# A change to a kernel

A Trainium2 kernel in raw Bass. Each change is traced through the code before it is run; then its result is given, and at the end why.

## The inputs

The reference program's inputs, by name, type and shape:

~~~text
x: float32 [32, 32, 256]
itok_B_1_198: int32 [32]
itok_Bx257_0_4111: int32 [32, 257]
itok_B_37_3939: int32 [32]
L0_cond_weights: float32 [200, 32, 32]
L1_cond_Wq: float32 [256, 256]
L1_cond_Wk: float32 [128, 256]
L1_cond_Wv: float32 [128, 256]
L1_cond_Wo: float32 [256, 256]
L1_cond_q_norm_scale: float32 [32]
L1_cond_k_norm_scale: float32 [32]
L1_cond_k_blocks: float32 [4112, 4, 16, 32]
L1_cond_v_blocks: float32 [4112, 4, 16, 32]
~~~

## The kernel

This version passes the check below. Parts that the changes do not touch are left out, as marked.

~~~python
from contextlib import ExitStack
import numpy as np
import concourse.bass as bass
from concourse import mybir
P = 128
B, C, T = 32, 32, 256
S = 200
H, G, HD = 8, 4, 32
H2 = H // G
BLOCK, WINDOW, NBLK = 16, 128, 257
NPHYS = 16 * NBLK
THETA, EPS = 10000.0, 1e-06
SCALE = 256.0 ** -0.5
QB = P // C
NQ = B // QB
ROWS = B * C
QUAD = 32
MS = WINDOW // BLOCK
EN = 3
NE = EN * B
KEYS = (MS + EN) * BLOCK
TAIL = EN * BLOCK
BH = P // MS
UNITS = B // 2
HALF = 4
KV = 2 * G * HD
BROW = BLOCK * KV
BIG = 8192.0
MASKED = 1e30
PI = float(np.float32(np.pi))
INV_2PI = float(np.float32(1 / (2 * np.pi)))
MAGIC = 1.5 * 2.0 ** 23
# ... lines 33 to 36 left out
ALU = mybir.AluOpType
ACT = mybir.ActivationFunctionType
X = mybir.AxisListType.X
def two_pi_parts():
    parts, rest = [], 2 * np.pi
    for _ in range(2):
        scale = 2.0 ** (11 - np.floor(np.log2(rest)))
        part = np.floor(rest * scale) / scale
        parts.append(float(part))
        rest -= part
    return parts + [float(np.float32(rest))]
CONST_COLS = {
# ... lines 49 to 69 left out
SPREAD_COLS = 3 * P
FIRST_CONSTS = 9
SECOND_CONSTS = 14
def const_slices():
    out, at = {}, 0
    for name, n in CONST_COLS.items():
        out[name] = slice(at, at + n)
        at += n
    return out, at
# ... lines 79 to 108 left out
def mask_constants():
    return np.zeros((1, 1), np.float32), np.zeros((1, 1), np.float32)
def build(nc, x, cond, kv_len, tables_len, cond_w, w_qkv, w_o, q_scale, k_scale, kv_rows,
# ... lines 112 to 114 left out
    tail_image = nc.dram_tensor("tail_image", (NE, BROW), F32, kind="Internal").ap()
    with ExitStack() as ctx:
        def sb(name, shape, dt=F32):
            return ctx.enter_context(nc.sbuf_tensor(name, shape, dt))
        def sem(name):
            return ctx.enter_context(nc.semaphore(name))
        cst = sb("cst", [P, width - SPREAD_COLS])
        at_cst = {name: slice(w.start - SPREAD_COLS, w.stop - SPREAD_COLS) for name, w in where.items()}
        def const(name, rows=slice(0, P)):
            return cst[rows, at_cst[name]]
        ident = const("ident")
# ... lines 126 to 141 left out
        KVt = sb("KVt", [P, BROW])
# ... lines 143 to 151 left out
        kvr_f = sb("kvr_f", [P, 2, B])
        from_b = sb("from_b", [P, B, EN], F16)
        key_b = sb("key_b", [P, B, EN], F16)
        entry_diag = sb("entry_diag", [NE, NE])
        entry_b = sb("entry_b", [P, NE])
# ... lines 157 to 159 left out
        idx_rep = sb("idx_rep", [P, 3], I32)
        row_pick = sb("row_pick", [NE, 2, NQ * EN])
        own_sel = sb("own_sel", [P, 2, NQ, EN])
        own = sb("own", [P, 2, NQ])
        lost = sb("lost", [P, NQ])
        dest_f = sb("dest_f", [P, NQ])
        idx_dest = sb("idx_dest", [P, NQ], I32)
        kvu = sb("kvu", [P, UNITS])
        lo = sb("lo", [P, UNITS])
        hi = sb("hi", [P, UNITS])
        first_key = sb("first_key", [P, UNITS])
        middle = sb("middle", [P, UNITS])
        reach = sb("reach", [P, UNITS])
        mask = sb("mask", [P, UNITS, KEYS], BF16)
        away = mask[:, :, :].bitcast(F16)
        posf = sb("posf", [P, NQ])
# ... lines 176 to 178 left out
        w1p = sb("w1p", [P, 2, HD])
        wneg = sb("wneg", [P, 2, HD // 2])
        cosw = sb("cosw", [P, 2, NQ, HD])
        sinw = sb("sinw", [P, 2, NQ, HD])
        x1 = sb("x1", [P, NQ, T])
        x1T = sb("x1T", [P, NQ, 2, P])
        ssk = sb("ssk", [P, NQ, G])
        ssq = sb("ssq", [P, NQ, H])
        rk1 = sb("rk1", [P, HALF, G, HD])
        rk2 = sb("rk2", [P, HALF, G, HD])
        newkv = sb("newkv", [P, NQ, KV])
        q_cos = x_sb
        q_sin = sb("q_sin", [P, NQ, H * HD])
        q_scale_rows = sb("q_scale_rows", [P, UNITS, G])
        V1 = sb("V1", [P, B, G * HD])
        V2 = sb("V2", [P, B, G * HD])
        KT = sb("KT", [P, B, KEYS])
        QT = sb("QT", [P, B, H2, C])
        Sm = sb("Sm", [P, 2, G, KEYS])
        nmax = sb("nmax", [P, UNITS, G])
        esum = sb("esum", [P, UNITS, G])
        rsum = sb("rsum", [P, UNITS, G])
        Pm = sb("Pm", [P, 3, G, KEYS])
        PT2 = sb("PT2", [P, 2, G, P])
        def reused(t, at, shape):
            flat = t.rearrange("p b h t -> p (b h t)") if len(t.shape) == 4 else t
            n = int(np.prod(shape))
            names = "abc"[:len(shape)]
            return flat[:, at:at + n].rearrange(f"p ({' '.join(names)}) -> p {' '.join(names)}",
                                                **dict(zip(names, shape)))
        PT1 = reused(newkv[:, :, :].rearrange("p j n -> p (j n)"), 0, (2, G, P))
        oT = reused(newkv[:, :, :].rearrange("p j n -> p (j n)"), 2 * G * P, (2, H2, P))
        spread_kv = KT[0:B, 6:9, :].rearrange("p b k -> p (b k)")[:, 0:SPREAD_COLS]
        wsel = KT[0:B, 0:6, :].rearrange("p b k -> p (b k)")[:, 0:C * C]
        turned = KT[0:B, 9:15, :].rearrange("p b k -> p (b k)")[:, 0:C * C].rearrange("c (b d) -> c b d", b=B)
        beats, later = (reused(QT[:, :, :, :], k * NQ * NE // 2, (NQ * NE // 2,)).bitcast(F16).rearrange(
            "p (j n) -> p j n", j=NQ) for k in range(2))
        sqk = reused(Sm[:, :, :, :], 0, (NQ, G, HD))
        sqq = reused(Pm[:, :, :, :], 0, (NQ, H, HD))
        bank = [ctx.enter_context(nc.psum_tensor(f"bank{i}", [P, 512], F32)) for i in range(8)]
        def two_tiles(i):
            return bank[i][:, :].rearrange("p (j n) -> p j n", j=2)
        ps_slots = bank[5][:, 0:3]
        ps_entry = bank[7][:, 0:NE]
        ps_rows = bank[6][:, 0:2 * NQ * EN]
        ps_S = bank[0:4]
        ps_PT1, ps_PT2 = bank[4], bank[5]
        ps_oT = bank[6][:, 0:2 * P]
        ps_y = bank[7][:, 0:T]
        l_kvcol, l_spread, l_kvrow, l_condcol, l_cst1, l_cst2, l_cst3, l_wq, l_wkv, l_wo, l_scale = (
# ... lines 229 to 244 left out
        values_here = [sem(f"values_here{q}") for q in range(NQ)]
# ... lines 246 to 253 left out
        mask_done = sem("mask_done")
        pad_zero = sem("pad_zero")
        diag_done = sem("diag_done")
        entry_ps = sem("entry_ps")
# ... lines 258 to 273 left out
        q_rms_done = sem("q_rms_done")
        q_read = sem("q_read")
        qrow_done = sem("qrow_done")
        x1_ps = sem("x1_ps")
        x1_done = sem("x1_done")
        qt_ps = sem("qt_ps")
        qt_done = sem("qt_done")
        kt_ps = sem("kt_ps")
        kt_act = sem("kt_act")
        kt_dve = sem("kt_dve")
        s_ps = [sem(f"s_ps{g}") for g in range(G)]
        masked_done = sem("masked_done")
        exp_done = sem("exp_done")
        rsum_done = sem("rsum_done")
        norm_done = sem("norm_done")
        pt1_ps = sem("pt1_ps")
        pt2_ps = sem("pt2_ps")
        pt1_done = sem("pt1_done")
        pt2_done = sem("pt2_done")
        ot_ps = sem("ot_ps")
        ot_done = sem("ot_done")
        y_ps = sem("y_ps")
        y_done = sem("y_done")
        y_stored = sem("y_stored")
        def every_partition(row, n):
            return row.rearrange("(a n) -> a n", a=1).to_broadcast([P, n])
        def half(g):
            return slice(HALF * g, HALF * (g + 1))
        wqkv_rows = w_qkv.rearrange("(k p) n -> p k n", p=P)
        table_cells = tables_len.rearrange("b (n a) -> (b n) a", a=1)
        cache_blocks = kv_rows.rearrange("(n o) f -> n (o f)", o=BLOCK)
        image_rows = tail_image.rearrange("n (o f) -> (n o) f", f=KV)
        KT_ACT = (0, 2, 4, 6)
        def copy_keys(copy, n):
            o = BLOCK // 4 * (n % 4)
            if 4 <= n < 8:
                return copy(KT[:, :, WINDOW:].rearrange("p b (e o) -> p b e o", o=BLOCK)[:, :, :, o:o + 4],
                            bank[min(n, 7)][:, 0:4 * NE].rearrange("p (o b e) -> p b e o", o=4, e=EN))
            batches = slice(BH * (n // 8), BH * (n // 8 + 1))
            return copy(KT[:, batches, 0:WINDOW].rearrange("p b (s o) -> p b s o", o=BLOCK)[:, :, :, o:o + 4],
                        bank[min(n, 7)][:, :].rearrange("p (o b s) -> p b s o", o=4, s=MS))
        block = ctx.enter_context(nc.Block())
        @block.sync
        def _(sp):
            x_rows = x.rearrange("(j p) f -> p j f", p=P)
            sp.dma_start(kv_col[:, :], kv_len.rearrange("(b a) -> b a", a=1)).then_inc(l_kvcol, 16)
            sp.dma_start(spread_kv, consts[0:B, where["spread_kv"]]).then_inc(l_spread, 16)
            for g in range(2):
                sp.dma_start(x_sb[:, half(g), :], x_rows[:, half(g), :]).then_inc(l_x[g], 16)
            sp.dma_start(wqkv_sb[:, :, H * HD:], wqkv_rows[:, :, H * HD:]).then_inc(l_wkv, 16)
            sp.dma_start(wqkv_sb[:, :, 0:H * HD], wqkv_rows[:, :, 0:H * HD]).then_inc(l_wq, 16)
            sp.wait_ge(tails_here, 16)
            sp.dma_start(tail_image, KVt[0:NE, :]).then_inc(tails_stored, 16)
            sp.dma_start(wo_sb[:, :, :], w_o.rearrange("(k p) n -> p k n", p=P)).then_inc(l_wo, 16)
            def cells(t):
                return t.rearrange("s (o f) -> s o f", f=KV)[:, :, G * HD:]
            def place_values(q):
                if q == 0:
                    sp.wait_ge(tails_again, 16)
                    sp.wait_ge(pad_zero, 2)
                if q % (NQ // 2) == 0:
                    sp.wait_ge(mains_here[q // (NQ // 2)], 16)
                    sp.wait_ge(mains_again[q // (NQ // 2)], 16)
                for b in range(QB * q, QB * (q + 1)):
                    at = MS * (b % BH)
                    sp.dma_start(V1[:, b, :], cells(KVm[at:at + MS, b // BH, :])).then_inc(values_here[q], 16)
                    sp.dma_start(V2[0:TAIL, b, :], cells(KVt[EN * b:EN * (b + 1), :])).then_inc(values_here[q], 16)
            for q in range(NQ):
                place_values(q)
            out_rows = out.rearrange("(j p) f -> p j f", p=P)
            for q in range(NQ):
                sp.wait_ge(y_done, q + 1)
                sp.dma_start(out_rows[:, q, :], x1[:, q, :]).then_inc(y_stored, 16)
            sp.wait_ge(y_stored, 16 * NQ)
        @block.gpsimd
        def _(pool):
            def pick(i):
                return bass.IndirectOffsetOnAxis(ap=i, axis=0)
            pool.wait_ge(l_condcol, 16)
            pool.indirect_dma_start(wsel[:, :], None, cond_w, pick(cond_col[:, 0:1]),
                                    bounds_check=S - 1, oob_is_err=False).then_inc(wsel_here, 16)
            pool.wait_ge(idx_table_done, 1)
            pool.indirect_dma_start(blk_i[0:NE, 2:3], None, table_cells, pick(idx_table[0:NE, 2:3]),
                                    bounds_check=B * (NBLK + 1) - 1, oob_is_err=False).then_inc(blk_tail_here, 16)
            for h in range(2):
                pool.indirect_dma_start(blk_i[:, h:h + 1], None, table_cells, pick(idx_table[:, h:h + 1]),
                                        bounds_check=B * (NBLK + 1) - 1, oob_is_err=False).then_inc(blk_main_here, 16)
            pool.wait_ge(blk_tail_here, 16)
            pool.indirect_dma_start(KVt[0:NE, :], None, cache_blocks, pick(blk_i[0:NE, 2:3]),
                                    bounds_check=NPHYS - 1, oob_is_err=False).then_inc(tails_here, 16)
            pool.wait_ge(blk_main_here, 32)
            pool.wait_ge(tails_here, 16)
            for h in range(2):
                pool.indirect_dma_start(KVm[:, h, :], None, cache_blocks, pick(blk_i[:, h:h + 1]),
                                        bounds_check=NPHYS - 1, oob_is_err=False).then_inc(mains_here[h], 16)
            pool.wait_ge(idx_dest_done, 1)
            pool.wait_ge(tails_stored, 16)
            for j in range(NQ):
                if j % HALF == 0:
                    pool.wait_ge(newk_done, j // HALF + 1)
                if j % 2 == 0:
                    pool.wait_ge(newv_done, j // 2 + 1)
                pool.indirect_dma_start(image_rows, pick(idx_dest[:, j:j + 1]), newkv[:, j, :], None,
                                        bounds_check=NE * BLOCK - 1, oob_is_err=False).then_inc(new_stored, 16)
            pool.wait_ge(new_stored, 16 * NQ)
            pool.wait_ge(idx_rep_done, 1)
            pool.indirect_dma_start(KVt[0:NE, :], None, tail_image, pick(idx_rep[0:NE, 2:3]),
                                    bounds_check=NE - 1, oob_is_err=False).then_inc(tails_again, 16)
            pool.wait_ge(mains_here[0], 16)
            pool.indirect_dma_start(KVm[:, 0, :], None, tail_image, pick(idx_rep[:, 0:1]),
                                    bounds_check=NE - 1, oob_is_err=False).then_inc(mains_again[0], 16)
            pool.wait_ge(mains_here[1], 16)
            pool.indirect_dma_start(KVm[:, 1, :], None, tail_image, pick(idx_rep[:, 1:2]),
                                    bounds_check=NE - 1, oob_is_err=False).then_inc(mains_again[1], 16)
            for u in range(UNITS):
                pool.wait_ge(rsum_done, u + 1)
                nc.gpsimd.tensor_tensor(
                    Pm[:, u % 3, :, :], Pm[:, u % 3, :, :],
                    rsum[:, u, :].rearrange("p (g a) -> p g a", a=1).to_broadcast([P, G, KEYS]),
                    ALU.mult).then_inc(norm_done, 1)
        @block.scalar
        def _(act):
            sizes = list(CONST_COLS.values())
            lead, first, second = (sum(sizes[:n]) for n in (1, FIRST_CONSTS, SECOND_CONSTS))
            act.dma_start(cond_col[:, :], cond.rearrange("(b a) -> b a", a=1)).then_inc(l_condcol, 16)
            act.dma_start(cst[:, 0:first - lead], consts[:, lead:first]).then_inc(l_cst1, 16)
            act.dma_start(kv_row[:, :], every_partition(kv_len, B)).then_inc(l_kvrow, 16)
            act.dma_start(cst[:, first - lead:second - lead], consts[:, first:second]).then_inc(l_cst2, 16)
            act.dma_start(cst[:, second - lead:], consts[:, second:]).then_inc(l_cst3, 16)
            act.dma_start(nscale[:, 0, :], every_partition(q_scale, HD)).then_inc(l_scale, 16)
            act.dma_start(nscale[:, 1, :], every_partition(k_scale, HD)).then_inc(l_scale, 16)
            act_steps = [0]
            def act_step(ins):
                act_steps[0] += 1
                ins.then_inc(act_own, 1)
            def act_sync():
                act.wait_ge(act_own, act_steps[0])
            nc.scalar.memzero(PT2[:, :, :, :].rearrange("p s g m -> p (s g m)")).then_inc(pad_zero, 1)
            nc.scalar.memzero(V2[:, :, :].rearrange("p b d -> p (b d)")).then_inc(pad_zero, 1)
            act.wait_ge(l_kvrow, 16)
            act.wait_ge(l_cst1, 16)
            plus, minus = (const("magic")[:, k:k + 1] for k in range(2))
            for c in range(QB):
                rows = slice(QUAD * c, QUAD * (c + 1))
                nc.scalar.activation(posf[rows, :], kv_row[rows, c:B:QB], ACT.Identity,
                                     bias=const("row_t", rows)).then_inc(pos_done, 1)
            act.wait_ge(pos_done, QB)
            for j in range(NQ):
                act_step(nc.scalar.activation(
                    ang[:, :, j, :],
                    const("inv_freq").rearrange("p (k f) -> p k f", k=1).to_broadcast([P, 2, HD // 2]),
                    ACT.Copy, scale=posf[:, j:j + 1]))
            act_sync()
            act_step(nc.scalar.activation(turns[:, 1, :, :], ang[:, 1, :, :], ACT.Identity, scale=INV_2PI,
                                          bias=const("quarter")))
# ... lines 429 to 432 left out
            nc.scalar.activation(turns[:, :, :, :], turns[:, :, :, :], ACT.Identity, bias=minus
                                 ).then_inc(turns_done, 1)
            act.wait_ge(trig_arg, 1)
            nc.scalar.activation(trig[:, :, :, :], ang[:, :, :, :], ACT.Sin).then_inc(trig_done, 1)
            act.wait_ge(x1T_ps, QB)
            for g in range(2):
                for i in range(QB):
                    nc.scalar.copy(x1T[:, half(g), :, QUAD * i:QUAD * (i + 1)].rearrange("p j k d -> p (j k) d"),
                                   bank[i][:, 256 * g:256 * (g + 1)].rearrange("p (n d) -> p n d", d=C)
                                   ).then_inc(x1T_done, 1)
            def split_kv(k):
                act.wait_ge(kv_ps, k + 1)
                nc.scalar.activation(sqk[:, 2 * k:2 * k + 2, :, :],
                                     two_tiles(4 + k)[:, :, 0:G * HD].rearrange("p j (h d) -> p j h d", d=HD),
                                     ACT.Square).then_inc(k_sq_done, 1)
                nc.scalar.copy(newkv[:, 2 * k:2 * k + 2, G * HD:], two_tiles(4 + k)[:, :, G * HD:]
                               ).then_inc(newv_done, 1)
            def root(rms, g, summed, done):
                act.wait_ge(summed, g + 1)
                nc.scalar.activation(rms[:, half(g), :], rms[:, half(g), :], ACT.Sqrt,
                                     bias=const("eps"), scale=1.0 / HD).then_inc(done, 1)
# ... lines 454 to 458 left out
            root(ssk, 1, k_ss_done, k_rms_done)
            act.wait_ge(limits_done, 2)
            act.wait_ge(l_cst3, 16)
            for u in range(UNITS):
                nc.scalar.activation(away[:, u, :], const("keys"), ACT.Abs, bias=middle[:, u:u + 1]
                                     ).then_inc(away_done, 1)
            for k in range(NQ // 2):
                act.wait_ge(qp_ps, k + 1)
                nc.scalar.activation(sqq[:, 2 * k:2 * k + 2, :, :],
                                     two_tiles(k).rearrange("p j (h d) -> p j h d", d=HD),
                                     ACT.Square).then_inc(q_sq_done, 1)
            for k in range(NQ // 2):
                act.wait_ge(x1_ps, k + 1)
                nc.scalar.copy(x1[:, 2 * k:2 * k + 2, :].rearrange("p j f -> p (j f)"), bank[4 + k][:, :]
                               ).then_inc(x1_done, 1)
            for k in range(NQ // 2):
                act.wait_ge(qt_ps, k + 1)
                nc.scalar.copy(QT[:, 8 * k:8 * (k + 1), :, :],
                               bank[4 + k][:, :].rearrange("p (h b t) -> p b h t", h=H2, b=8)).then_inc(qt_done, 1)
            act.wait_ge(q_ss_done, 2)
            for i in range(QB):
                for h in range(H2):
                    src = slice(QUAD * i, QUAD * (i + 1))
                    to = slice(64 * (i % 2) + QUAD * h, 64 * (i % 2) + QUAD * (h + 1))
                    nc.scalar.activation(q_scale_rows[to, i // 2:UNITS:2, :], ssq[src, :, G * h:G * (h + 1)],
                                         ACT.Sqrt, bias=const("eps", src), scale=1.0 / HD).then_inc(q_rms_done, 1)
            def place_keys(n):
                act.wait_ge(kt_ps, n + 1)
                copy_keys(nc.scalar.copy, n).then_inc(kt_act, 1)
            for n in KT_ACT:
                place_keys(n)
            def exps(u):
                for g in range(G):
                    act.wait_ge(masked_done, G * u + g + 1)
                    if u >= 3 and g == 0:
                        act.wait_ge(pt1_ps, u - 2)
                        act.wait_ge(pt2_ps, u - 2)
                    nc.scalar.activation(Pm[:, u % 3, g, :], Sm[:, u % 2, g, :], ACT.Exp, scale=-1.0,
                                         bias=nmax[:, u, g:g + 1], accum_out=esum[:, u, g:g + 1]
                                         ).then_inc(exp_done, 1)
            def copy_pt1(u):
                act.wait_ge(pt1_ps, u + 1)
                if u >= 2:
                    act.wait_ge(ot_ps, u - 1)
                nc.scalar.copy(PT1[:, u % 2, :, :].rearrange("p g m -> p (g m)"), ps_PT1[:, :]).then_inc(pt1_done, 1)
            for n in range(UNITS + 2):
                if n < UNITS:
                    exps(n)
                if n < 4:
                    place_keys(8 + n)
                if n >= 2:
                    copy_pt1(n - 2)
        @block.vector
        def _(dve):
            steps = [0]
            def step(ins):
                steps[0] += 1
                ins.then_inc(dve_own, 1)
            def sync():
                dve.wait_ge(dve_own, steps[0])
            def link(ins):
                step(ins)
                sync()
# ... lines 522 to 531 left out
            link(nc.vector.transpose(turned.rearrange("c b d -> c d b"),
                                     wsel.rearrange("b (c d) -> b d c", c=C)))
            for i in range(QB):
                nc.vector.tensor_tensor(
                    wcd[QUAD * i:QUAD * (i + 1), :, :], turned[:, i:B:QB, :],
                    const("eye32", slice(0, C)).rearrange("p (a d) -> p a d", a=1).to_broadcast([C, NQ, C]), ALU.add
                ).then_inc(wcd_done, 1)
            dve.wait_ge(l_kvrow, 16)
# ... lines 540 to 543 left out
            def per_entry(t):
                return t.rearrange("p (b a) -> p b a", a=1).to_broadcast([P, B, EN])
# ... lines 546 to 549 left out
            for par in range(2):
# ... lines 551 to 553 left out
                step(nc.vector.tensor_scalar(first_key[rows, :], kvr_f[rows, 1, par:B:2], -float(BLOCK),
                                             float(WINDOW), ALU.mult, ALU.add))
            dve.wait_ge(pos_done, QB)
            step(nc.vector.tensor_copy(pos_i[:, :], posf[:, :]))
            link(nc.vector.tensor_scalar(kvj_i[:, :], posf[:, :], const("row_t"), None, ALU.subtract))
# ... lines 559 to 573 left out
            def per_tile_entry(t):
                return t.rearrange("p (j a) -> p j a", a=1).to_broadcast([P, NQ, NE])
            def entries(t):
                return t.rearrange("p (a n) -> p a n", a=1).to_broadcast([P, NQ, NE])
# ... lines 578 to 595 left out
            nc.vector.tensor_scalar(entry_diag[:, :], const("ident", slice(0, NE))[:, 0:NE], blk_f[0:NE, 2:3], None,
                                    ALU.mult).then_inc(diag_done, 1)
# ... lines 598 to 639 left out
            def per_tile(w):
                return w.rearrange("p (a f) -> p a f", a=1).to_broadcast([P, NQ, nh])
            def rotation_tables(part):
                for at in (0, nh):
                    step(nc.vector.tensor_tensor(cosw[:, part, :, at:at + nh], trig[:, 1, :, :],
                                                 per_tile(w1p[:, part, at:at + nh]), ALU.mult))
                step(nc.vector.tensor_tensor(sinw[:, part, :, 0:nh], trig[:, 0, :, :],
                                             per_tile(wneg[:, part, :]), ALU.mult))
                link(nc.vector.tensor_tensor(sinw[:, part, :, nh:], trig[:, 0, :, :],
                                             per_tile(w1p[:, part, 0:nh]), ALU.mult))
            def table(t, part, tile, at, n, heads):
                return t[:, part, tile:tile + 2, at:at + n].rearrange("p j (a d) -> p j a d", a=1).to_broadcast(
                    [P, 2, heads, n])
            def rotate_keys(g):
                for k in range(2):
                    dve.wait_ge(newv_done, 2 * g + k + 1)
                    src = two_tiles(4 + 2 * g + k)[:, :, 0:G * HD].rearrange("p j (h d) -> p j h d", d=HD)
                    tile, at = 2 * (2 * g + k), slice(2 * k, 2 * k + 2)
                    step(nc.vector.tensor_tensor(rk1[:, at, :, :], src, table(cosw, 1, tile, 0, HD, G),
                                                 ALU.mult))
                    step(nc.vector.tensor_tensor(rk2[:, at, :, 0:nh], src[:, :, :, nh:],
                                                 table(sinw, 1, tile, 0, nh, G), ALU.mult))
                    step(nc.vector.tensor_tensor(rk2[:, at, :, nh:], src[:, :, :, 0:nh],
                                                 table(sinw, 1, tile, nh, nh, G), ALU.mult))
                sync()
            def scaled(rows, r1, rms, g, heads):
                return nc.vector.tensor_tensor(
                    rows.rearrange("p j (h d) -> p j h d", d=HD), r1[:, :, :, :],
                    rms[:, half(g), :].rearrange("p j (h a) -> p j h a", a=1).to_broadcast([P, HALF, heads, HD]),
                    ALU.mult)
# ... lines 670 to 679 left out
            def heads(t, k):
                return t[:, 2 * k:2 * k + 2, :].rearrange("p j (h d) -> p j h d", d=HD)
# ... lines 682 to 690 left out
            for g in range(2):
                nc.vector.tensor_reduce(ssq[:, half(g), :], sqq[:, half(g), :, :], X, ALU.add).then_inc(q_ss_done, 1)
            for u in range(UNITS):
                dve.wait_ge(away_done, u + 1)
                nc.vector.tensor_scalar(mask[:, u, :], away[:, u, :], reach[:, u:u + 1], MASKED,
                                        ALU.is_gt, ALU.mult).then_inc(mask_done, 1)
            dve.wait_ge(q_rms_done, 2 * QB)
            link(nc.vector.reciprocal(q_scale_rows[:, :, :], q_scale_rows[:, :, :]))
            for n in range(8):
                if n not in KT_ACT:
                    dve.wait_ge(kt_ps, n + 1)
                    copy_keys(nc.vector.tensor_copy, n).then_inc(kt_dve, 1)
            def masked(u):
                if u == 0:
                    dve.wait_ge(mask_done, UNITS)
                if u >= 2:
                    dve.wait_ge(exp_done, G * (u - 1))
                for g in range(G):
                    dve.wait_ge(s_ps[g], u + 1)
                    nc.vector.tensor_tensor_reduce(
                        Sm[:, u % 2, g, :], ps_S[g][:, 0:KEYS], mask[:, u, :], q_scale_rows[:, u, g:g + 1], 3e38,
                        ALU.add, ALU.min,
                        nmax[:, u, g:g + 1]).then_inc(masked_done, 1)
            def invert(u):
                dve.wait_ge(exp_done, G * (u + 1))
                nc.vector.reciprocal(rsum[:, u, :], esum[:, u, :]).then_inc(rsum_done, 1)
            def copy_pt2(u):
                dve.wait_ge(pt2_ps, u + 1)
                if u == 0:
                    dve.wait_ge(pad_zero, 1)
                if u >= 2:
                    dve.wait_ge(ot_ps, u - 1)
                nc.vector.tensor_copy(PT2[0:TAIL, u % 2, :, :].rearrange("p g m -> p (g m)"), ps_PT2[0:TAIL, :]
                                      ).then_inc(pt2_done, 1)
            def copy_ot(q):
                dve.wait_ge(ot_ps, 2 * (q + 1))
                if q >= 2:
                    dve.wait_ge(y_ps, q - 1)
                nc.vector.tensor_copy(oT[:, q % 2, :, :].rearrange("p h (i t) -> p i h t", i=QB),
                                      ps_oT.rearrange("p (i h t) -> p i h t", i=QB, h=H2)).then_inc(ot_done, 1)
            def finish_y(q):
                dve.wait_ge(y_ps, q + 1)
                if q == 0:
                    dve.wait_ge(x1_done, NQ // 2)
                nc.vector.tensor_tensor(x1[:, q, :], ps_y, x1[:, q, :], ALU.add).then_inc(y_done, 1)
            for n in range(UNITS + 4):
                if n < UNITS:
                    masked(n)
                if 1 <= n < UNITS + 1:
                    invert(n - 1)
                if 2 <= n < UNITS + 2:
                    copy_pt2(n - 2)
                if n >= 4 and n % 2 == 0:
                    copy_ot((n - 4) // 2)
                if n >= 5 and n % 2 == 1:
                    finish_y((n - 5) // 2)
        @block.tensor
        def _(pe):
            def x1_columns(j):
                for k in range(2):
                    for i in range(QB):
                        rows = slice(QUAD * i, QUAD * (i + 1))
                        last = nc.tensor.matmul(bank[i][:, C * (2 * j + k):C * (2 * j + k + 1)],
                                                x_sb[rows, j, P * k:P * (k + 1)], wcd[rows, j, :],
                                                start=True, stop=True, skip_group_check=True)
                        if j == NQ - 1 and k == 1:
                            last.then_inc(x1T_ps, 1)
            def project(k, to, columns, done):
                for j in range(2):
                    for f in range(2):
                        last = nc.tensor.matmul(to[:, j, :], x1T[:, 2 * k + j, f, :], wqkv_sb[:, f, columns],
                                                start=(f == 0), stop=(f == 1))
                last.then_inc(done, 1)
            pe.wait_ge(l_spread, 16)
            pe.wait_ge(slots_done, 1)
            for k in range(3):
                last = nc.tensor.matmul(ps_slots[:, k:k + 1], spread_kv[:, P * k:P * (k + 1)], slot_f[:, :],
                                        start=(k == 0), stop=(k == 2), skip_group_check=True)
            last.then_inc(slots_ps, 1)
            for g in range(2):
                pe.wait_ge(l_x[g], 16)
            pe.wait_ge(wcd_done, QB)
            for j in range(NQ):
                x1_columns(j)
            pe.wait_ge(l_cst3, 16)
            pe.wait_ge(diag_done, 1)
            nc.tensor.matmul(ps_entry, const("ones", slice(0, NE)), entry_diag[:, :], start=True, stop=True
                             ).then_inc(entry_ps, 1)
            pe.wait_ge(rows_pick_done, 1)
            nc.tensor.matmul(ps_rows, const("same_i", slice(0, NE)), row_pick[:, :, :].rearrange("p w n -> p (w n)"),
                             start=True, stop=True).then_inc(rows_ps, 1)
            pe.wait_ge(l_wkv, 16)
            for k in range(NQ // 2):
                pe.wait_ge(x1T_done, QB * (k // 2 + 1))
                if k == 2:
                    pe.wait_ge(rows_taken, 1)
# ... lines 787 to 790 left out
            for k in range(NQ // 2):
                pe.wait_ge(newv_done, k + 1)
                pe.wait_ge(newk_done, k // 2 + 1)
                for j in range(2):
                    for f in range(2):
                        last = nc.tensor.transpose(two_tiles(4 + k)[:, j, P * f:P * (f + 1)],
                                                   x1T[:, 2 * k + j, f, :], ident)
                last.then_inc(x1_ps, 1)
            def q_columns(k):
                pe.wait_ge(qrow_done, 3 * (k + 1))
                pe.wait_ge(x1_done, k + 1)
                for h in range(H2):
                    for j in range(2):
                        for part in (q_cos, q_sin):
                            last = nc.tensor.matmul(bank[4 + k][:, 256 * h + P * j:256 * h + P * (j + 1)],
                                                    part[:, 2 * k + j, P * h:P * (h + 1)], ident,
                                                    start=(part is q_cos), stop=(part is q_sin))
                last.then_inc(qt_ps, 1)
            for k in range(NQ // 2):
                q_columns(k)
            def k_columns(n):
                o = 4 * (n % 4)
                for k in range(4):
                    keys = slice((o + k) * KV, (o + k) * KV + G * HD)
                    if 4 <= n < 8:
                        last = nc.tensor.transpose(bank[min(n, 7)][:, NE * k:NE * (k + 1)], KVt[0:NE, keys],
                                                   ident[0:NE, 0:NE])
                    else:
                        last = nc.tensor.transpose(bank[min(n, 7)][:, P * k:P * (k + 1)], KVm[:, n // 8, keys], ident)
                last.then_inc(kt_ps, 1)
            pe.wait_ge(mains_here[0], 16)
            for n in range(8):
# ... lines 823 to 829 left out
            def scores(u):
                if u == 0:
                    pe.wait_ge(kt_act, len(KT_ACT))
                    pe.wait_ge(kt_dve, 8 - len(KT_ACT))
                if u == UNITS // 2:
                    pe.wait_ge(kt_act, len(KT_ACT) + 4)
                for par in range(2):
                    b = 2 * u + par
                    for g in range(G):
                        if u >= 1 and par == 0:
                            pe.wait_ge(masked_done, G * (u - 1) + g + 1)
                        rows = slice(QUAD * g, QUAD * (g + 1))
                        last = nc.tensor.matmul(ps_S[g][64 * par:64 * (par + 1), 0:KEYS],
                                                QT[rows, b, :, :].rearrange("p h t -> p (h t)"), KT[rows, b, :],
                                                start=True, stop=True, skip_group_check=True)
                        if par == 1:
                            last.then_inc(s_ps[g], 1)
            def p_columns(u):
                pe.wait_ge(norm_done, u + 1)
                if u >= 1:
                    pe.wait_ge(pt1_done, u)
                for g in range(G):
                    last = nc.tensor.transpose(ps_PT1[:, P * g:P * (g + 1)], Pm[:, u % 3, g, 0:WINDOW], ident)
                last.then_inc(pt1_ps, 1)
                if u >= 1:
                    pe.wait_ge(pt2_done, u)
                for g in range(G):
                    last = nc.tensor.transpose(ps_PT2[0:TAIL, P * g:P * (g + 1)], Pm[:, u % 3, g, WINDOW:], ident)
                last.then_inc(pt2_ps, 1)
            def values(u):
                if u % 2 == 0:
                    pe.wait_ge(values_here[u // 2], 16 * 2 * QB)
                if u % 2 == 0 and u >= 2:
                    pe.wait_ge(ot_done, u // 2)
                pe.wait_ge(pt1_done, u + 1)
                pe.wait_ge(pt2_done, u + 1)
                for vals, cols in ((V1, PT1), (V2, PT2)):
                    for par in range(2):
                        for g in range(G):
                            at = P * (u % 2) + 64 * par
                            last = nc.tensor.matmul(
                                ps_oT[QUAD * g:QUAD * (g + 1), at:at + 64], vals[:, 2 * u + par, HD * g:HD * (g + 1)],
                                cols[:, u % 2, g, 64 * par:64 * (par + 1)],
                                start=(vals is V1 and u % 2 == 0 and par == 0), stop=True, skip_group_check=True)
                last.then_inc(ot_ps, 1)
            def output(q):
                if q == 0:
                    pe.wait_ge(l_wo, 16)
                if q == 0:
                    pe.wait_ge(kt_act, len(KT_ACT) + 4)
                else:
                    pe.wait_ge(y_done, q)
                pe.wait_ge(ot_done, q + 1)
                for h in range(H2):
                    last = nc.tensor.matmul(ps_y, oT[:, q % 2, h, :], wo_sb[:, h, :], start=(h == 0), stop=(h == 1))
                last.then_inc(y_ps, 1)
            for n in range(UNITS + 4):
                if n < UNITS:
                    scores(n)
                if n < 4:
                    if n == 0:
                        pe.wait_ge(mains_here[1], 16)
                        pe.wait_ge(mains_again[1], 16)
                    else:
                        pe.wait_ge(kt_act, len(KT_ACT) + n)
                    k_columns(8 + n)
                if 3 <= n < UNITS + 3:
                    values(n - 3)
                if 2 <= n < UNITS + 2:
                    p_columns(n - 2)
                if n >= 5 and n % 2 == 1:
                    output((n - 5) // 2)
def kernel(x, itok_B_1_198, itok_Bx257_0_4111, itok_B_37_3939, L0_cond_weights, L1_cond_Wq, L1_cond_Wk,
           L1_cond_Wv, L1_cond_Wo, L1_cond_q_norm_scale, L1_cond_k_norm_scale, L1_cond_k_blocks,
           L1_cond_v_blocks):
    import concourse.bacc as bacc
    import ml_dtypes
    from concourse.bass_utils import run_bass_kernel_spmd as run
    def q_order(w):
        return np.asarray(w).reshape(G, H2, HD, -1).transpose(1, 0, 2, 3).reshape(H * HD, -1)
    wo_T = np.asarray(L1_cond_Wo).T
    mask_left, mask_band = mask_constants()
    arrays = {
        "x": np.asarray(x).reshape(ROWS, T),
        "cond": np.asarray(itok_B_1_198),
        "kv_len": np.asarray(itok_B_37_3939),
        "tables_len": np.concatenate([np.asarray(itok_Bx257_0_4111), np.asarray(itok_B_37_3939)[:, None]], axis=1),
        "cond_w": np.asarray(L0_cond_weights).reshape(S, C * C),
        "w_qkv": np.concatenate([q_order(L1_cond_Wq).T, np.asarray(L1_cond_Wk).T, np.asarray(L1_cond_Wv).T], axis=1),
        "w_o": q_order(wo_T),
        "q_scale": np.asarray(L1_cond_q_norm_scale),
        "k_scale": np.asarray(L1_cond_k_norm_scale),
        "kv_rows": np.concatenate([np.asarray(a).transpose(0, 2, 1, 3).reshape(NPHYS * BLOCK, G * HD)
                                   for a in (L1_cond_k_blocks, L1_cond_v_blocks)], axis=1),
        "consts": constants(),
        "mask_left": mask_left.astype(ml_dtypes.bfloat16),
        "mask_band": mask_band.astype(ml_dtypes.bfloat16),
    }
    nc = bacc.Bacc("TRN2", target_bir_lowering=False, num_devices=1)
    arrays = {k: np.ascontiguousarray(a) for k, a in arrays.items()}
    aps = [nc.dram_tensor(k, a.shape, mybir.dt.from_np(a.dtype), kind="ExternalInput").ap()
           for k, a in arrays.items()]
    out = nc.dram_tensor("out", (ROWS, T), F32, kind="ExternalOutput").ap()
    new_rows = nc.dram_tensor("new_rows", (ROWS, 2 * G * HD), F32, kind="Internal").ap()
    dyn_mask = nc.dram_tensor("dyn_mask", (B, KEYS), BF16, kind="Internal").ap()
    build(nc, *aps, out, new_rows, dyn_mask)
    r = run(nc, [arrays], core_ids=[0])
    return r.results[0]["out"].reshape(B, C, T)
~~~

## The check

Each version is built for the chip and then run in the instruction-level simulator with its race detector on. The run must end, and the outputs must be finite and agree with the reference within bounds. A version can fail by a data race, a semaphore race, a deadlock, NaN or inf, wrong values, a read of memory that it has not written, or a refusal by the build. The simulator fills memory that was never written with NaN and refuses most reads of bytes that still belong to an earlier tile. The race detector takes semaphore waits and drains, with what follows from them, as order. Queue order serves between TensorE's matmuls and transposes, except in the row-tile case below; on another engine it does not order a compute instruction's write after an earlier compute instruction's read, whatever the distance. It also counts as data races, when nothing orders them, two engines on one PSUM bank and 32-partition quadrant, reads included; two matmuls from different row tiles of one tiling mode into one bank and quadrant; and two Pool instructions in which different Q7 cores both read or both write the same 16 partitions, the cores being counted from each operand's start partition. A wait on an engine's compute instruction covers its earlier compute instructions. Most reads of SBUF or PSUM bytes last written under another tensor's name are refused, padding included.

## Change 1, to the kernel above

~~~diff
--- before.py
+++ after.py
@@ -199,6 +199,7 @@
         esum = sb("esum", [P, UNITS, G])
         rsum = sb("rsum", [P, UNITS, G])
         Pm = sb("Pm", [P, 3, G, KEYS])
+        Pt = sb("Pt", [P, 2, G, 2, 64])
         PT2 = sb("PT2", [P, 2, G, P])
         def reused(t, at, shape):
             flat = t.rearrange("p b h t -> p (b h t)") if len(t.shape) == 4 else t
@@ -286,11 +287,13 @@
         exp_done = sem("exp_done")
         rsum_done = sem("rsum_done")
         norm_done = sem("norm_done")
+        tail_norm_done = sem("tail_norm_done")
         pt1_ps = sem("pt1_ps")
         pt2_ps = sem("pt2_ps")
         pt1_done = sem("pt1_done")
         pt2_done = sem("pt2_done")
         ot_ps = sem("ot_ps")
+        quad_ps = sem("quad_ps")
         ot_done = sem("ot_done")
         y_ps = sem("y_ps")
         y_done = sem("y_done")
@@ -337,7 +340,8 @@
                 for b in range(QB * q, QB * (q + 1)):
                     at = MS * (b % BH)
                     sp.dma_start(V1[:, b, :], cells(KVm[at:at + MS, b // BH, :])).then_inc(values_here[q], 16)
-                    sp.dma_start(V2[0:TAIL, b, :], cells(KVt[EN * b:EN * (b + 1), :])).then_inc(values_here[q], 16)
+                    odd = 64 * (b // 2 % 2)
+                    sp.dma_start(V2[odd:odd + TAIL, b, :], cells(KVt[EN * b:EN * (b + 1), :])).then_inc(values_here[q], 16)
             for q in range(NQ):
                 place_values(q)
             out_rows = out.rearrange("(j p) f -> p j f", p=P)
@@ -387,10 +391,15 @@
                                     bounds_check=NE - 1, oob_is_err=False).then_inc(mains_again[1], 16)
             for u in range(UNITS):
                 pool.wait_ge(rsum_done, u + 1)
-                nc.gpsimd.tensor_tensor(
-                    Pm[:, u % 3, :, :], Pm[:, u % 3, :, :],
-                    rsum[:, u, :].rearrange("p (g a) -> p g a", a=1).to_broadcast([P, G, KEYS]),
-                    ALU.mult).then_inc(norm_done, 1)
+                inverse = rsum[:, u, :].rearrange("p (g a) -> p g a", a=1)
+                nc.gpsimd.tensor_tensor(Pm[:, u % 3, :, 0:WINDOW], Pm[:, u % 3, :, 0:WINDOW],
+                                        inverse.to_broadcast([P, G, WINDOW]), ALU.mult).then_inc(norm_done, 1)
+                if u == 0:
+                    pool.wait_ge(pad_zero, 2)
+                if u >= 4 and u % 2 == 0:
+                    pool.wait_ge(pt2_ps, u // 2 - 1)
+                nc.gpsimd.tensor_tensor(Pt[:, u // 2 % 2, :, u % 2, 0:TAIL], Pm[:, u % 3, :, WINDOW:],
+                                        inverse.to_broadcast([P, G, TAIL]), ALU.mult).then_inc(tail_norm_done, 1)
         @block.scalar
         def _(act):
             sizes = list(CONST_COLS.values())
@@ -408,8 +417,8 @@
                 ins.then_inc(act_own, 1)
             def act_sync():
                 act.wait_ge(act_own, act_steps[0])
-            nc.scalar.memzero(PT2[:, :, :, :].rearrange("p s g m -> p (s g m)")).then_inc(pad_zero, 1)
             nc.scalar.memzero(V2[:, :, :].rearrange("p b d -> p (b d)")).then_inc(pad_zero, 1)
+            nc.scalar.memzero(Pt[:, :, :, :, :].rearrange("p s g u k -> p (s g u k)")).then_inc(pad_zero, 1)
             act.wait_ge(l_kvrow, 16)
             act.wait_ge(l_cst1, 16)
             plus, minus = (const("magic")[:, k:k + 1] for k in range(2))
@@ -492,7 +501,7 @@
                     act.wait_ge(masked_done, G * u + g + 1)
                     if u >= 3 and g == 0:
                         act.wait_ge(pt1_ps, u - 2)
-                        act.wait_ge(pt2_ps, u - 2)
+                        act.wait_ge(tail_norm_done, u - 2)
                     nc.scalar.activation(Pm[:, u % 3, g, :], Sm[:, u % 2, g, :], ACT.Exp, scale=-1.0,
                                          bias=nmax[:, u, g:g + 1], accum_out=esum[:, u, g:g + 1]
                                          ).then_inc(exp_done, 1)
@@ -714,16 +723,14 @@
             def invert(u):
                 dve.wait_ge(exp_done, G * (u + 1))
                 nc.vector.reciprocal(rsum[:, u, :], esum[:, u, :]).then_inc(rsum_done, 1)
-            def copy_pt2(u):
-                dve.wait_ge(pt2_ps, u + 1)
-                if u == 0:
-                    dve.wait_ge(pad_zero, 1)
-                if u >= 2:
-                    dve.wait_ge(ot_ps, u - 1)
-                nc.vector.tensor_copy(PT2[0:TAIL, u % 2, :, :].rearrange("p g m -> p (g m)"), ps_PT2[0:TAIL, :]
+            def copy_pt2(q):
+                dve.wait_ge(pt2_ps, q + 1)
+                if q >= 2:
+                    dve.wait_ge(quad_ps, q - 1)
+                nc.vector.tensor_copy(PT2[:, q % 2, :, :].rearrange("p g m -> p (g m)"), ps_PT2[:, :]
                                       ).then_inc(pt2_done, 1)
             def copy_ot(q):
-                dve.wait_ge(ot_ps, 2 * (q + 1))
+                dve.wait_ge(quad_ps, q + 1)
                 if q >= 2:
                     dve.wait_ge(y_ps, q - 1)
                 nc.vector.tensor_copy(oT[:, q % 2, :, :].rearrange("p h (i t) -> p i h t", i=QB),
@@ -738,8 +745,8 @@
                     masked(n)
                 if 1 <= n < UNITS + 1:
                     invert(n - 1)
-                if 2 <= n < UNITS + 2:
-                    copy_pt2(n - 2)
+                if n >= 3 and n % 2 == 1 and n < UNITS + 3:
+                    copy_pt2((n - 3) // 2)
                 if n >= 4 and n % 2 == 0:
                     copy_ot((n - 4) // 2)
                 if n >= 5 and n % 2 == 1:
@@ -851,10 +858,12 @@
                 for g in range(G):
                     last = nc.tensor.transpose(ps_PT1[:, P * g:P * (g + 1)], Pm[:, u % 3, g, 0:WINDOW], ident)
                 last.then_inc(pt1_ps, 1)
-                if u >= 1:
-                    pe.wait_ge(pt2_done, u)
+            def p_tail_columns(q):
+                pe.wait_ge(tail_norm_done, 2 * (q + 1))
+                if q >= 1:
+                    pe.wait_ge(pt2_done, q)
                 for g in range(G):
-                    last = nc.tensor.transpose(ps_PT2[0:TAIL, P * g:P * (g + 1)], Pm[:, u % 3, g, WINDOW:], ident)
+                    last = nc.tensor.transpose(ps_PT2[:, P * g:P * (g + 1)], Pt[:, q % 2, g, :, :].rearrange("p u k -> p (u k)"), ident)
                 last.then_inc(pt2_ps, 1)
             def values(u):
                 if u % 2 == 0:
@@ -862,16 +871,25 @@
                 if u % 2 == 0 and u >= 2:
                     pe.wait_ge(ot_done, u // 2)
                 pe.wait_ge(pt1_done, u + 1)
-                pe.wait_ge(pt2_done, u + 1)
-                for vals, cols in ((V1, PT1), (V2, PT2)):
-                    for par in range(2):
-                        for g in range(G):
-                            at = P * (u % 2) + 64 * par
+                for par in range(2):
+                    for g in range(G):
+                        at = P * (u % 2) + 64 * par
+                        last = nc.tensor.matmul(
+                            ps_oT[QUAD * g:QUAD * (g + 1), at:at + 64], V1[:, 2 * u + par, HD * g:HD * (g + 1)],
+                            PT1[:, u % 2, g, 64 * par:64 * (par + 1)],
+                            start=(u % 2 == 0 and par == 0), stop=True, skip_group_check=True)
+                last.then_inc(ot_ps, 1)
+            def tail_part(q):
+                pe.wait_ge(pt2_done, q + 1)
+                for par in range(2):
+                    for g in range(G):
+                        for odd in range(2):
+                            b, at = QB * q + 2 * odd + par, P * odd + 64 * par
                             last = nc.tensor.matmul(
-                                ps_oT[QUAD * g:QUAD * (g + 1), at:at + 64], vals[:, 2 * u + par, HD * g:HD * (g + 1)],
-                                cols[:, u % 2, g, 64 * par:64 * (par + 1)],
-                                start=(vals is V1 and u % 2 == 0 and par == 0), stop=True, skip_group_check=True)
-                last.then_inc(ot_ps, 1)
+                                ps_oT[QUAD * g:QUAD * (g + 1), at:at + 64], V2[:, b, HD * g:HD * (g + 1)],
+                                PT2[:, q % 2, g, 64 * par:64 * (par + 1)],
+                                start=False, stop=True, skip_group_check=True)
+                last.then_inc(quad_ps, 1)
             def output(q):
                 if q == 0:
                     pe.wait_ge(l_wo, 16)
@@ -895,8 +913,12 @@
                     k_columns(8 + n)
                 if 3 <= n < UNITS + 3:
                     values(n - 3)
+                    if n % 2 == 0:
+                        tail_part((n - 4) // 2)
                 if 2 <= n < UNITS + 2:
                     p_columns(n - 2)
+                    if n % 2 == 1:
+                        p_tail_columns((n - 3) // 2)
                 if n >= 5 and n % 2 == 1:
                     output((n - 5) // 2)
 def kernel(x, itok_B_1_198, itok_Bx257_0_4111, itok_B_37_3939, L0_cond_weights, L1_cond_Wq, L1_cond_Wk,
~~~

### Trace

1. Hunks, in order.
- A new SBUF tensor `Pt` [P,2,G,2,64] F32, 4096 bytes per partition.
- New semaphores `tail_norm_done` and `quad_ps`.
- `place_values`: V2 tails of odd units go to rows 64:112 instead of 0:48.
- Pool: one multiply becomes two; the head stays in `Pm`, the tail goes to `Pt`, with new waits on `pad_zero` and `pt2_ps`.
- ACT: the PT2 memzero is removed and a `Pt` memzero added; `exps` waits on `tail_norm_done` instead of `pt2_ps`.
- DVE: `copy_pt2` runs per pair of units over 128 partitions; `copy_ot` waits on `quad_ps`.
- PE: `p_tail_columns(q)` and `tail_part(q)` are split off from `p_columns` and `values`; loop calls are added.

2. Space. Major visible tensors: KVt 16384, KVm 32768 (by its indexing), V1 and V2 32768, KT 22528, QT 8192, Sm 5632, Pm 8448, PT2 4096, five 8192-byte row tensors 40960, rk1/rk2 4096, mask 5632, cosw/sinw 4096, projection weights about 6144. That is about 191.7 KB. Small tensors and constants add perhaps 13 KB, partly left out: constants. With `Pt` the estimate is near 209,000 of about 212,992 bytes (208 KiB usable). It appears to fit, but the total cannot be formed exactly; some risk stays.

3. Are the Pool operands legal? Both inputs and the output are SBUF: `Pm[:, u % 3, :, WINDOW:]` and `inverse.to_broadcast([P, G, TAIL])` are [128,4,48], and `Pt[:, u // 2 % 2, :, u % 2, 0:TAIL]` is [128,4,48]. All start at partition 0, so each Q7 core stays on its own 16 partitions. The two Pool instructions touch disjoint columns of `Pm`, so neither needs the other.

4. Who initialises `Pt` before its whole [128,128] block is transposed? ACT's `memzero(Pt...)` is the second `pad_zero` increment; Pool at u=0 does `pool.wait_ge(pad_zero, 2)` before its first write. Columns 48:64 of each half stay zero. PE sees the zeros through Pool's `tail_norm_done`, which follows that wait. V2's memzero is the first increment, and SP still waits for 2 before writing V2. Both increments are ACT's, and no wait for 1 remains. Closed.

5. Does anything read unwritten PT2 now that its memzero is gone? `copy_pt2(q)` writes `PT2[:, q % 2, :, :]` over all 128 partitions and all 512 columns. Its source `ps_PT2[:, :]` is filled by four 128x128 transposes. No row is left over.

6. Pt slot reuse. u=0,1 use slot 0, u=2,3 slot 1, u=4 slot 0 again. At u=4 Pool waits `pt2_ps >= 1`, which `p_tail_columns(0)` supplies after reading slot 0. u=5 is behind the same Pool wait. At u=6 the value is 2, at u=14 it is 6, which is q=5, the previous user of slot 1 (q=7). `p_tail_columns` waits `tail_norm_done >= 2(q+1)`, thus both halves are written. The Pool write-after-write is ordered through that PE wait and `pt2_ps`. Closed.

7. Pm slot reuse. `exps(3)` overwrites slot 0. Head reader: `p_columns(0)`, covered by `pt1_ps >= 1`. Tail reader: now Pool, covered by `tail_norm_done >= 1`. The PE no longer reads columns 128:176. At u=15 both waits are 13, for u=12, the same slot. Pool's reads of exp results follow `rsum_done`, whose producer waits `exp_done`. The replacement wait names the right reader.

8. Do row and unit indices agree? `odd = 64 * (b // 2 % 2)`: b=0,1 give 0, b=2,3 give 64, b=4 gives 0. `Pt` viewed as (u k) puts unit parity at 64u, so PT2 row 64..111 holds the odd unit's tail. In `tail_part(0)`, odd=1, par=1: b=3, output columns 192:256, V2[:,3] nonzero only in rows 64:112, PT2 columns 64:128. The even unit's rows meet zeros in V2. For q=7, b runs 28..31. PT2 column m is the query partition, as for PT1. The values are the original sums.

9. PSUM accumulation in bank 6. Each quadrant g gets `start` only at even u, par=0. Per the Trainium skill's PSUM page, that clears the bits over the 2 KiB bank for the written quadrant; later first writes to other columns overwrite and then later ones add. The four V1 column blocks are disjoint; `tail_part(q)` with `start=False` comes after `values(2q+1)`, so all bits in columns 0:256 are set and it adds. `values(2q+2)` starts again only after `ot_done >= q+1`, and `copy_ot(q)` waits `quad_ps >= q+1`. The clear cannot hit an open pair. All these matmuls use full 128-row contraction, so no row-tile conflict arises.

10. Other reuse. PT1: `copy_pt1(u)` waits `ot_ps >= u-1`, still one increment per `values`, after its last PT1 read. PT2: `copy_pt2(2)` waits `quad_ps >= 1`, after `tail_part(0)`. Bank 5: `p_tail_columns(1)` waits `pt2_done >= 1`, so PE and DVE do not meet. Rows 48:128 of bank 5 are newly written, but its earlier key block was copied by DVE over all partitions, and `scores(0)` waits `kt_dve` 4. V2: `values(2q)` already waited `values_here[q]` for all 128 counts, earlier on PE.

11. Deadlock by hand. PE n=3: scores(3), values(0), p_columns(1), p_tail_columns(0). The last needs `tail_norm_done` 2, Pool u=1, from invert(1) at DVE n=2. DVE n=3 copy_pt2(0) then gives `pt2_done` 1. PE n=4: scores(4), values(1), which needs `pt1_done` 2 from ACT n=3, then tail_part(0). DVE n=4: masked(4) is fed by scores(4), invert(3), then copy_ot(0) waits `quad_ps` 1. PE n=5 scores(5) needs masked(4), done; values(2) needs `ot_done` 1, done; p_columns(3) needs Pool u=3, fed by invert(3), which precedes copy_ot(0). No cycle.
Middle, n=9: p_columns(7) needs invert(7) at DVE n=8, and p_tail_columns(3) needs Pool u=7; Pool's u=6 wait is `pt2_ps` 2, from PE n=5. 
Last: p_tail_columns(7) and copy_pt2(7) at n=17, tail_part(7) and copy_ot(7) at n=18, output(7) and finish_y(7) at n=19. Each index 0..7 occurs once.

12. Weighing. No ordering, indexing, initialisation or cycle fault was found. The riskiest new access is Pool's write into `Pt` slot 0 at u=4, closed by `pool.wait_ge(pt2_ps, u // 2 - 1)`. The inexact SBUF total remains the chief doubt. The forecast is a pass.

Verdict before the run: it passes the check (chance of passing: 90 in 100).

### Result

The version passed the check.

## Why change 1 passed

A near version failed with a data race:

~~~text
PsumBankConflict: PSUM bank conflict (core 0): PE WRITE(bank6) and the earlier PE WRITE(bank6) both use PSUM bank 6, partitions 0-31, and nothing orders them: the earlier instruction is PE instruction #266 and engine PE is only synchronized with PE instructions through #249. PSUM collision: two Tensor Engine matmuls from different row tiles (stationary operands at SBUF partitions 0 and 64, tiling mode 64x32) write the same PSUM bank quadrant (partitions 0-31 and 0-31) without ordering. The PE array runs different row tiles of one tiling mode concurrently; on trn2 this is NRT error 1004 (PSUM_COLLISION) at 4 or more fp32 columns per matmul and silently wrong sums at 1-2 columns.
[cut]
~~~

From that version to this one:

~~~diff
--- before.py
+++ after.py
@@ -192,5 +192,5 @@
         q_scale_rows = sb("q_scale_rows", [P, UNITS, G])
         V1 = sb("V1", [P, B, G * HD])
-        V2 = sb("V2", [P, NQ, 2, G * HD])
+        V2 = sb("V2", [P, B, G * HD])
         KT = sb("KT", [P, B, KEYS])
         QT = sb("QT", [P, B, H2, C])
@@ -342,5 +342,5 @@
                     sp.dma_start(V1[:, b, :], cells(KVm[at:at + MS, b // BH, :])).then_inc(values_here[q], 16)
                     odd = 64 * (b // 2 % 2)
-                    sp.dma_start(V2[odd:odd + TAIL, b // QB, b % 2, :], cells(KVt[EN * b:EN * (b + 1), :])).then_inc(values_here[q], 16)
+                    sp.dma_start(V2[odd:odd + TAIL, b, :], cells(KVt[EN * b:EN * (b + 1), :])).then_inc(values_here[q], 16)
             for q in range(NQ):
                 place_values(q)
@@ -418,5 +418,5 @@
             def act_sync():
                 act.wait_ge(act_own, act_steps[0])
-            nc.scalar.memzero(V2[:, :, :, :].rearrange("p q r d -> p (q r d)")).then_inc(pad_zero, 1)
+            nc.scalar.memzero(V2[:, :, :].rearrange("p b d -> p (b d)")).then_inc(pad_zero, 1)
             nc.scalar.memzero(Pt[:, :, :, :, :].rearrange("p s g u k -> p (s g u k)")).then_inc(pad_zero, 1)
             act.wait_ge(l_kvrow, 16)
@@ -885,8 +885,8 @@
                     for g in range(G):
                         for odd in range(2):
-                            rows, at = slice(64 * odd, 64 * (odd + 1)), P * odd + 64 * par
+                            b, at = QB * q + 2 * odd + par, P * odd + 64 * par
                             last = nc.tensor.matmul(
-                                ps_oT[QUAD * g:QUAD * (g + 1), at:at + 64], V2[rows, q, par, HD * g:HD * (g + 1)],
-                                PT2[rows, q % 2, g, 64 * par:64 * (par + 1)],
+                                ps_oT[QUAD * g:QUAD * (g + 1), at:at + 64], V2[:, b, HD * g:HD * (g + 1)],
+                                PT2[:, q % 2, g, 64 * par:64 * (par + 1)],
                                 start=False, stop=True, skip_group_check=True)
                 last.then_inc(quad_ps, 1)
~~~

The easiest place to break was `tail_part`: both units of a pair add into bank 6, and their tails sit at rows 0:48 and 64:112. The near version contracted only the tail's half, `V2[rows, q, par, ...]` with `rows = slice(64 * odd, 64 * (odd + 1))`. For one `g`, the `odd=0` and `odd=1` matmuls had stationary operands at partitions 0 and 64 and wrote one quadrant of bank 6.

Its message reports that conflict: tiling mode 64x32, partitions 0-31 (so `g=0`), no order after PE instruction #249. The pair is likely an `odd=0` and an `odd=1` matmul of one `g`; the message does not name their source lines. Disjoint columns (`at = P * odd + 64 * par`) do not help, because the rule counts bank and quadrant.

That rule is in the message and in the Trainium skill's PSUM page: different row tiles of one tiling mode must not write one bank quadrant at once, and TensorE queue order does not separate them.

Here `V2[:, b, ...]` and `PT2[:, q % 2, ...]` contract all 128 rows, so there is one row tile and queue order serves. The sum stays right because each `b` has its own V2 plane, zeroed by the `memzero`, with its tail at `odd:odd + TAIL`; the other unit's PT2 rows meet zeros.

On a chip. No chip run of this version is shown, and a pass in the simulator leaves that open.

The trace in hindsight. The forecast was right. Step 9 decided it: "All these matmuls use full 128-row contraction, so no row-tile conflict arises", with step 8 showing that the other unit's rows meet zeros in V2. The near version's run confirms that this was the live risk, although step 12 ranked the `Pt` reuse as riskiest. Recounted values hold: `pt2_ps` waits 1, 2 and 6 at u=4, 6 and 14; `tail_norm_done` 13 at u=15; 128 counts in `values_here[q]`; a visible total of 191,744 bytes. Step 2's 13 KB of small tensors was a guess resting on left-out lines; the pass settles its space doubt.

To carry over. When matmuls that accumulate into one PSUM bank and quadrant have their operands placed at different partition offsets, check whether they contract partial row slices, since TensorE queue order does not cover different row tiles of one tiling mode. If they contract all rows instead, check that the unused stationary rows are zero and that the moving rows are written and finite.
